# A change to a kernel

A Trainium2 kernel in raw Bass. Each change is traced through the code before it is run; then its result is given, and at the end why.

## The inputs

The reference program's inputs, by name, type and shape:

~~~text
L0_attn_a_x: float32 [2, 1024, 128]
L0_attn_a_w_qkv: float32 [384, 128]
L0_attn_a_w_proj: float32 [128, 128]
L0_attn_a_b_proj: float32 [128]
L0_attn_a_lambda_q1: float32 [4]
L0_attn_a_lambda_k1: float32 [4]
L0_attn_a_lambda_q2: float32 [4]
L0_attn_a_lambda_k2: float32 [4]
L0_attn_a_sub_norm_w: float32 [8]
L0_attn_b_Wq: float32 [128, 128]
L0_attn_b_Wk: float32 [128, 128]
L0_attn_b_Wv: float32 [128, 128]
L0_attn_b_Wo: float32 [128, 128]
L0_attn_b_bo: float32 [128]
L0_ffn_centroids: float32 [64, 128]
L0_ffn_expert_biases: float32 [64]
L0_ffn_Ws_up: float32 [128, 64]
L0_ffn_Ws_down: float32 [64, 128]
L0_ffn_W_up: float32 [64, 128, 64]
L0_ffn_W_down: float32 [64, 64, 128]
~~~

## The kernel

This version passes the check below. Parts that the changes do not touch are left out, as marked.

~~~python
from contextlib import ExitStack
import numpy as np
import concourse.bass as bass
from concourse import mybir
F32 = mybir.dt.float32
F32R = mybir.dt.float32r
BF16 = mybir.dt.bfloat16
ALU = mybir.AluOpType
ACT = mybir.ActivationFunctionType
AX_X = mybir.AxisListType.X
P = 128
BATCH, SEQ, DIM = 2, 1024, 128
NT = BATCH * SEQ // P
TB = SEQ // P
TOK = BATCH * SEQ
BANK = 512
NCH = TOK // BANK
LN_EPS = 1e-5
HEADS_A = 16
HD_A = DIM // HEADS_A // 2
SUBS = 2 * HEADS_A
R = 4
GPB = SUBS // R
NG = BATCH * GPB
VD = 2 * HD_A
SCALE_A = HD_A ** -0.5
LAMBDA_INIT = 0.8 - 0.6 * float(np.exp(-0.3 * 0))
EPS_A = 1e-5
Q_SLOTS = (0, 0, 0, 1, 1, 2)
K_SLOTS = (0, 1, 2, 0, 1, 0)
SHIFT_ROW = HD_A * len(Q_SLOTS)
STRIP = 32
QPG = 2 * TB
NQ = NG * QPG
LEAD = 20
BODY = 2 * QPG
HEAD_Q = 4
LOOPS = (NQ - BODY) // BODY
PRING = 4
HEADS_B = 16
HD_B = DIM // HEADS_B
SCALE_B = float(1.0 / np.sqrt(HD_B))
S0 = HEADS_B
S1 = SEQ // S0
E, F, TOPK = 64, 64, 8
PAIRS = E // 2
UNITS = PAIRS + 1
LAG = 3
def max_pass_items():
    index = {}
    for g in range(-LEAD, NQ + 4):
        for key in quad_items(g):
            index[key] = len(index)
    return index
def quad_items(g):
    items = []
    if 0 <= g + LEAD < NQ:
        items.append(("max", g + LEAD, 0))
    if (g + 3) % QPG == 0 and 0 <= (g + 3) // QPG < NG:
        items.append(("shift", (g + 3) // QPG))
    if g >= 10 and (g - 10) % TB == 0 and (g - 10) // TB < 2 * NG:
        items.append(("out", (g - 10) // TB // 2, (g - 10) // TB % 2))
    if 0 <= g + LEAD < NQ:
        items.append(("max", g + LEAD, 1))
    return items
ITEM = max_pass_items()
ITEMS_PER_BODY = 2 * BODY + 2 + 4
def ring_order(names):
    return {n: i for i, n in enumerate(names)}
A_ITEM = ring_order(
# ... lines 71 to 76 left out
D_ITEM = ring_order(
    [("qk", j, c) for c in range(NCH) for j in range(2)] + [("proj", c) for c in range(NCH)]
    + [("aff", 0, h) for h in range(2)] + [("out_b", c) for c in range(NCH)] + [("aff", 1, h) for h in range(2)])
def hybrid_layer(nc, x, w_qkv, w_proj, b_proj, lam_q1, lam_k1, lam_q2, lam_k2, sub_w,
                 w_q, w_k, w_v, w_o, b_o, cent, e_bias, ws_up, ws_down, w_up, w_down, out):
    ctx = ExitStack()
    with ctx:
        names = [0]
        def sb(name, shape, dt=F32, where=ctx):
            return where.enter_context(nc.sbuf_tensor(name, shape, dt))
        def sem(name):
            return ctx.enter_context(nc.semaphore(name))
        X = sb("X", [P, NT, DIM])
        XC = sb("XC", [P, NT, DIM])
        SQ = sb("SQ", [P, NT, DIM])
        XT = sb("XT", [P, TOK])
        ln_s = sb("ln_s", [P, NT]); ln_m = sb("ln_m", [P, NT]); ln_v = sb("ln_v", [P, NT])
        ln_sd = sb("ln_sd", [P, NT]); ln_r = sb("ln_r", [P, NT]); ln_t = sb("ln_t", [P, NT])
        WUH = sb("WUH", [P, E * F], F32R); WUL = sb("WUL", [P, E * F], F32R)
        WDH = sb("WDH", [P, PAIRS * DIM], F32R); WDL = sb("WDL", [P, PAIRS * DIM], F32R)
        WSUH = sb("WSUH", [P, P], F32R); WSUL = sb("WSUL", [P, P], F32R)
        WSDH = sb("WSDH", [P, DIM], F32R); WSDL = sb("WSDL", [P, DIM], F32R)
        SEL = sb("SEL", [P, PAIRS * P], F32R)
        ident = sb("ident", [P, P]); identb = sb("identb", [P, P], BF16)
        WQKV = sb("WQKV", [P, 3, DIM]); WPRJ = sb("WPRJ", [P, DIM]); CENT = sb("CENT", [E, DIM])
        WT = sb("WT", [P, 4, DIM])
        CT = sb("CT", [P, E]); WVT = sb("WVT", [P, DIM])
        T8 = sb("T8", [P, HD_B]); H16 = sb("H16", [P, HEADS_B])
        BLK = sb("BLK", [P, DIM])
        WB = sb("WB", [P, 4, DIM])
        BPROJ = sb("BPROJ", [P, DIM]); BO = sb("BO", [P, DIM]); EBIAS = sb("EBIAS", [P, E])
        SUBW = sb("SUBW", [P, VD])
        LAM = sb("LAM", [P, 4, HD_A]); lam_p = sb("lam_p", [P, 2, HD_A]); lam_s = sb("lam_s", [P, 2])
        lam_e = sb("lam_e", [P, 2]); neg_lam = sb("neg_lam", [P, 1])
        VALL = sb("VALL", [P, NG, TB, 2 * VD])
        prep = ExitStack()
        RAWU = sb("RAWU", [P, E * F], where=prep); RAWD = sb("RAWD", [P, PAIRS * DIM], where=prep)
        PARTS = sb("PARTS", [P, 3, 2, TOK], BF16, where=prep)
        R1 = sb("R1", [P, 2, BANK], where=prep)
        SELF = SQ
        RAWSU = sb("RAWSU", [P, P], where=prep); RAWSD = sb("RAWSD", [P, DIM], where=prep)
        ZEROS = sb("ZEROS", [P, SEQ], BF16, where=prep); ONES = sb("ONES", [P, SEQ], BF16, where=prep)
        prep.close()
        attn = ExitStack()
        PR = sb("PR", [P, PRING, R, BANK], where=attn)
        QA = sb("QA", [P, 2, SEQ], BF16, where=attn); KA = sb("KA", [P, 2, SEQ], BF16, where=attn)
        QB = sb("QB", [P, 2, SEQ], BF16, where=attn); KB = sb("KB", [P, 2, SEQ], BF16, where=attn)
        OTS = sb("OTS", [P, 2, BANK], where=attn)
        VG = sb("VG", [P, 2, TB, 2, STRIP], where=attn)
        NEGMAX = sb("NEGMAX", [P, 2, R * TB], where=attn); SHR = sb("SHR", [P, R * TB], where=attn)
        SHP = sb("SHP", [P, 2, 3 * R * TB], BF16, where=attn)
        SHT = sb("SHT", [3 * R * TB, 2, P], BF16, where=attn)
        ZERO = sb("ZERO", [P, R * TB], where=attn)
        RD = sb("RD", [P, 4 * R], where=attn); TM = sb("TM", [P, 4 * R, VD], where=attn)
        O = sb("O", [P, NG, TB, 2 * VD], where=attn)
        rms_s = sb("rms_s", [P, NG * TB * 2], where=attn); rms_sd = sb("rms_sd", [P, NG * TB * 2], where=attn)
        rms_r = sb("rms_r", [P, NG * TB * 2], where=attn); rms_t = sb("rms_t", [P, NG * TB * 2], where=attn)
        attn.close()
        bctx = ExitStack()
        GRAM = sb("GRAM", [P, BATCH, DIM], where=bctx); GK = sb("GK", [P, BATCH, DIM], where=bctx)
        QK = sb("QK", [P, BATCH, DIM], where=bctx); QKR = sb("QKR", [P, BATCH * HEADS_B], where=bctx)
        EN = sb("EN", [P, BATCH, HEADS_B], where=bctx); en_m = sb("en_m", [P, BATCH], where=bctx)
        en_s = sb("en_s", [P, BATCH], where=bctx); en_r = sb("en_r", [P, BATCH], where=bctx)
        MIXT = sb("MIXT", [P, BATCH, DIM], where=bctx); MIX = sb("MIX", [P, BATCH, DIM], where=bctx)
        VMIX = sb("VMIX", [P, BATCH, DIM], where=bctx)
        VP = sb("VP", [P, BATCH, S0, S1], where=bctx); RT = sb("RT", [P, BATCH, SEQ], where=bctx)
        bctx.close()
        XH = sb("XH", [P, TOK], F32R); XL = sb("XL", [P, TOK], F32R)
        CWT = sb("CWT", [P, TOK], F32R)
        AFF = sb("AFF", [P, NT, E]); BI = sb("BI", [P, NT, E]); BR = sb("BR", [P, NT, E])
        EX, CH = AFF, SQ
        CWH = sb("CWH", [P, NT, E], F32R); CWL = sb("CWL", [P, NT, E], F32R)
        top8 = sb("top8", [P, NT, TOPK]); wsum = sb("wsum", [P, NT]); wrec = sb("wrec", [P, NT])
        SI = sb("SI", [P, 3, BANK]); HF = sb("HF", [P, 3, BANK])
        HH = sb("HH", [P, 3, BANK], F32R); HL = sb("HL", [P, 3, BANK], F32R)
        YS = sb("YS", [P, BANK])
        PS = ctx.enter_context(nc.psum_tensor("PS", [P, 8, BANK], F32))
        q_stack = nc.dram_tensor("q_stack", (NG, R, STRIP, SEQ), BF16, kind="Internal").ap()
        k_stack = nc.dram_tensor("k_stack", (NG, R, STRIP, SEQ), BF16, kind="Internal").ap()
        mixed_d = nc.dram_tensor("mixed_d", (BATCH, S0, HEADS_B, HD_B, S1), F32, kind="Internal").ap()
        shift_d = nc.dram_tensor("shift_d", (2, 3, R, SEQ), BF16, kind="Internal").ap()
        ld_x, ld_w, ld_mix, ld_exp, ld_b = (sem(n) for n in ("ld_x", "ld_w", "ld_mix", "ld_exp", "ld_b"))
        ident_ok, identb_ok, const_ok, sel_f, sel_r = (sem(n) for n in ("ident_ok", "identb_ok", "const_ok", "sel_f", "sel_r"))
        a_full, a_free, d_full, d_free = (sem(n) for n in ("a_full", "a_free", "d_full", "d_free"))
        dve_step = sem("dve_step")
        pool_step = sem("pool_step")
        xc_ok, sq_ok, ve_ok, sd_ok, xn_ok = (sem(n) for n in ("xc_ok", "sq_ok", "ve_ok", "sd_ok", "xn_ok"))
        lam_in, lam_exp = sem("lam_in"), sem("lam_exp")
        qk_hi, qk_r1, qk_mid, qk_lo = (sem(n) for n in ("qk_hi", "qk_r1", "qk_mid", "qk_lo"))
        st_w = [sem(f"st_w{b}") for b in range(BATCH)]
        w_hi, w_lo = sem("w_hi"), sem("w_lo")
        xb_ok = sem("xb_ok")
        qa_ld = [sem(f"qa_ld{u}") for u in range(2)]
        kb_ld = [sem(f"kb_ld{u}") for u in range(2)]
        m_full, m_free, s_full, p_ready = (sem(n) for n in ("m_full", "m_free", "s_full", "p_ready"))
        av_done, o_evac, o_done, v_cp = (sem(n) for n in ("av_done", "o_evac", "o_done", "v_cp"))
        rd_ok = sem("rd_ok")
        sh_split, sh_w, sh_r = sem("sh_split"), sem("sh_w"), sem("sh_r")
        rms_sq, rms_ve, rms_sq2, rms_on = (sem(n) for n in ("rms_sq", "rms_ve", "rms_sq2", "rms_on"))
        xh_ok, xl_ok = sem("xh_ok"), sem("xl_ok")
        aff_ok, ex_ok, ch_ok = sem("aff_ok"), sem("ex_ok"), sem("ch_ok")
        z_full, silu_ok, c_full, hf_ok = (sem(n) for n in ("z_full", "silu_ok", "c_full", "hf_ok"))
        hh_ok, hl_ok, down_ok = sem("hh_ok"), sem("hl_ok"), sem("down_ok")
        y_evac, t_full, t_done = sem("y_evac"), sem("t_full"), sem("t_done")
        blk_ok, b_pe, b_dve, b_exp = (sem(n) for n in ("blk_ok", "b_pe", "b_dve", "b_exp"))
        mix_w = [sem(f"mix_w{b}") for b in range(BATCH)]
        mix_r = [sem(f"mix_r{b}") for b in range(BATCH)]
        stored = sem("stored")
        block = ctx.enter_context(nc.Block())
        @block.sync
        def _(sp):
# ... lines 188 to 197 left out
            for b in range(BATCH):
                sp.wait_ge(qk_mid, 4 * (b + 1))
                sp.wait_ge(qk_lo, 4 * (b + 1))
                if b == 0:
                    sp.wait_ge(const_ok, 2)
                gs = slice(b * GPB, (b + 1) * GPB)
                for j, (stack, slots) in enumerate(((q_stack, Q_SLOTS), (k_stack, K_SLOTS))):
                    def rows(lo):
                        return stack[gs, :, lo:lo + HD_A, :].rearrange("g r d n -> (g r) d n")
                    for c, part in enumerate(slots):
                        sp.dma_start(rows(HD_A * c), PARTS[:, part, j, b * SEQ:(b + 1) * SEQ]).then_inc(st_w[b], 16)
                    fill = ZEROS if j == 0 else ONES
                    sp.dma_start(rows(SHIFT_ROW), fill[:]).then_inc(st_w[b], 16)
                    sp.dma_start(rows(SHIFT_ROW + HD_A), ZEROS[:]).then_inc(st_w[b], 16)
            def load(tiles, u, g, done):
                for b in range(BATCH):
                    sp.wait_ge(st_w[b], STW)
                for t, stack, there in zip(tiles, (q_stack, k_stack), done):
                    src = stack[bass.ds(g, 1), :, :, :].rearrange("o r s n -> (o r s) n")
                    sp.dma_start(t[:, u, :], src).then_inc(there, 16)
            STW = 16 * 2 * (len(Q_SLOTS) + 2)
            load((QA, KA), 0, 0, (qa_ld[0], qa_ld[0]))
            load((QB, KB), 0, 0, (sh_w, kb_ld[0]))
            load((QA, KA), 1, 1, (qa_ld[1], qa_ld[1]))
            def shift_rows(i, s):
                u = s % 2
                sp.wait_ge(m_free, i * ITEMS_PER_BODY + (ITEM["shift", s] + 1))
                sp.dma_start(shift_d[u].rearrange("a r (t n) -> (a r t) n", n=P), SHT[:, u, :]).then_inc(sh_w, 16)
                sp.wait_ge(sh_w, i * 64 + 32 * (s + 1))
                for r in range(R):
                    lo = STRIP * r + SHIFT_ROW
                    sp.dma_start(QB[lo:lo + 3, u, :], shift_d[u, :, r, :]).then_inc(sh_r, 16)
            def group_loads(i, s, more=True):
                u = s % 2
                if s >= 2:
                    sp.wait_ge(s_full, i * (R * BODY) + R * QPG * (s - 1))
                if s:
                    load((QB, KB), u, i * 2 + s, (sh_w, kb_ld[u]))
                shift_rows(i, s)
                if more:
                    sp.wait_ge(m_full, i * ITEMS_PER_BODY + (ITEM["max", QPG * s + QPG - 1, 1] + 1))
                    load((QA, KA), u, i * 2 + (s + 2), (qa_ld[u], qa_ld[u]))
            group_loads(0, 0)
            group_loads(0, 1)
            with sp.Fori(0, NG // 2 - 2) as i:
                for s in (2, 3):
                    group_loads(i, s)
            for s in (NG - 2, NG - 1):
                group_loads(0, s, False)
            for b in range(BATCH):
# ... lines 248 to 258 left out
        def _(pool):
            nsteps = [0]
            def link(ins):
                nsteps[0] += 1
                ins.then_inc(pool_step, 1)
                pool.wait_ge(pool_step, nsteps[0])
# ... lines 265 to 268 left out
            pool.dma_start(RAWD[:].rearrange("p (j d) -> p j d", d=DIM),
                           w_down.rearrange("(j e) f d -> (e f) j d", e=2)).then_inc(ld_exp, 16)
            link(nc.gpsimd.memset(RAWSU[:], 0.0))
            link(nc.gpsimd.memset(RAWSD[:], 0.0))
            pool.dma_start(RAWSU[:, 0:F], ws_up).then_inc(ld_exp, 16)
            pool.dma_start(RAWSD[0:F, :], ws_down).then_inc(ld_exp, 16)
            for j, w in enumerate((w_q, w_k, w_v, w_o)):
                pool.dma_start(WB[:, j, :], w).then_inc(ld_b, 16)
            pool.wait_ge(ident_ok, 1)
            nc.gpsimd.tensor_copy(identb[:], ident[:]).then_inc(identb_ok, 1)
            nc.gpsimd.memset(ZEROS[:], 0.0).then_inc(const_ok, 1)
            nc.gpsimd.memset(ONES[:], 1.0).then_inc(const_ok, 1)
            pool.wait_ge(ld_mix, 16 * 8)
            pool.wait_ge(xc_ok, 1)
            nc.gpsimd.tensor_tensor(X[:], X[:], BPROJ[:].unsqueeze(1).to_broadcast([P, NT, DIM]), op=ALU.add).then_inc(xb_ok, 1)
            pool.wait_ge(sq_ok, 1)
            pool.wait_ge(ve_ok, 1)
            for h in range(2):
                sel = SELF[:].rearrange("p t c -> p (t c)").rearrange("p (j e f) -> p j e f", e=2, f=F)
                if h:
                    pool.wait_ge(sel_r, 1)
                link(nc.gpsimd.memset(SELF[:], 0.0))
                for base in (0, -E):
                    ins = nc.gpsimd.affine_select(out=sel, in_=sel, compare_op=ALU.not_equal, fill=1.0,
                                                  base=base - h * PAIRS, pattern=[[-2, PAIRS // 2], [-1, 2], [0, F]],
                                                  channel_multiplier=1)
                    if base == 0:
                        link(ins)
                ins.then_inc(sel_f, 1)
            pool.wait_ge(w_lo, 4)
            for b in range(BATCH):
                pool.wait_ge(st_w[b], 16 * 2 * (len(Q_SLOTS) + 2))
            link(nc.gpsimd.memset(ZERO[:], 0.0))
            link(nc.gpsimd.memset(VG[:], 0.0))
            link(nc.gpsimd.memset(VG[:, :, :, :, VD:VD + 1], 1.0))
            def values(u, g):
                pool.wait_ge(a_free, A_ITEM["va", NCH - 1] + 1)
                nc.gpsimd.tensor_copy(
                    VG[:, u, :, :, 0:VD],
                    VALL[:, bass.ds(g, 1), :, :].rearrange("p o t (h d) -> p (o t) h d", d=VD)).then_inc(v_cp, 1)
            def shift_parts(i, s):
                pool.wait_ge(m_free, i * ITEMS_PER_BODY + (ITEM["max", QPG * s + QPG - 1, 1] + 1))
                u, w = s % 2, R * TB
                nc.gpsimd.tensor_tensor(SHP[:, u, 0:w], NEGMAX[:, u, :], ZERO[:], op=ALU.add).then_inc(sh_split, 1)
                pool.wait_ge(sh_split, i * 8 + (4 * s + 1))
                nc.gpsimd.tensor_tensor(SHR[:], NEGMAX[:, u, :], SHP[:, u, 0:w], op=ALU.subtract).then_inc(sh_split, 1)
                pool.wait_ge(sh_split, i * 8 + (4 * s + 2))
                nc.gpsimd.tensor_tensor(SHP[:, u, w:2 * w], SHR[:], ZERO[:], op=ALU.add).then_inc(sh_split, 1)
                pool.wait_ge(sh_split, i * 8 + (4 * s + 3))
                nc.gpsimd.tensor_tensor(SHP[:, u, 2 * w:3 * w], SHR[:], SHP[:, u, w:2 * w], op=ALU.subtract).then_inc(sh_split, 1)
                pool.wait_ge(sh_split, i * 8 + (4 * s + 4))
            values(0, 0)
# ... lines 321 to 328 left out
            pool.wait_ge(xc_ok, 3)
            nc.gpsimd.tensor_tensor(X[:], X[:], BO[:].unsqueeze(1).to_broadcast([P, NT, DIM]), op=ALU.add).then_inc(xb_ok, 1)
        @block.scalar
        def _(act):
            def evac(key, dst, src):
                n = A_ITEM[key]
                act.wait_ge(a_full, n + 1)
                nc.scalar.activation(dst, src(n % 4), ACT.Copy).then_inc(a_free, 1)
            def ln_squares(k):
                act.wait_ge(xc_ok, k + 1)
                nc.scalar.activation(SQ[:], XC[:], ACT.Square).then_inc(sq_ok, 1)
            def ln_root(k):
                act.wait_ge(ve_ok, k + 1)
                nc.scalar.activation(ln_sd[:], ln_v[:], ACT.Sqrt).then_inc(sd_ok, 1)
            def ln_transposed(k):
                for c in range(NCH):
                    evac(("xT", k, c), XT[:, c * BANK:(c + 1) * BANK], lambda n: PS[:, n, :])
# ... lines 346 to 355 left out
            for c in range(NCH):
                for j in range(2):
                    n, cols = D_ITEM["qk", j, c], slice(c * BANK, (c + 1) * BANK)
                    act.wait_ge(d_full, n + 1)
                    nc.scalar.activation(PARTS[:, 0, j, cols], PS[:, 4 + n % 4, :], ACT.Copy).then_inc(qk_hi, 1)
                    act.wait_ge(qk_r1, n + 1)
                    nc.scalar.activation(PARTS[:, 1, j, cols], R1[:, n % 2, :], ACT.Copy).then_inc(qk_mid, 1)
            for c in range(NCH):
                b, h = c // 2, c % 2
                evac(("va", c), VALL[:, b * GPB:(b + 1) * GPB, h * 4:(h + 1) * 4, :].rearrange("p g t v -> p t g v"),
                     lambda n: PS[:, n, :].rearrange("p (t g v) -> p t g v", t=4, g=GPB))
            act.wait_ge(ld_exp, 64)
            for dst, src in ((WUH, RAWU), (WDH, RAWD), (WSUH, RAWSU), (WSDH, RAWSD)):
                nc.scalar.activation(dst[:], src[:], ACT.Copy).then_inc(w_hi, 1)
            for h in range(2):
                act.wait_ge(sel_f, h + 1)
                half = PAIRS // 2 * P
                nc.scalar.activation(SEL[:, h * half:(h + 1) * half], SELF[:].rearrange("p t c -> p (t c)"), ACT.Copy).then_inc(sel_r, 1)
            act.wait_ge(w_lo, 4)
            for b in range(BATCH):
                act.wait_ge(st_w[b], 16 * 2 * (len(Q_SLOTS) + 2))
            def exp_quad(i, s):
                g = i * BODY + s
                if s >= HEAD_Q:
                    act.wait_ge(av_done, g - (PRING - 1))
                for r in range(R):
                    n = R * s + r
                    act.wait_ge(s_full, g * R + (r + 1))
                    nc.scalar.activation(PR[:, s % PRING, r, :], PS[:, 4 + n % 3, :], ACT.Exp, scale=SCALE_A).then_inc(p_ready, 1)
                    if r == 1 and s >= 9 and (s - 9) % TB == 0:
                        evac_out(i, s)
            def evac_out(i, s):
                g, half = (s - 9) // QPG, (s - 9) // TB % 2
                act.wait_ge(av_done, i * BODY + (s - 1))
                before = ITEM["out", g - 1, half] + 1 if g else ITEM["out", g + 1, half] + 1 - ITEMS_PER_BODY
                assert before > 0
                act.wait_ge(m_full, i * ITEMS_PER_BODY + before)
                nc.scalar.activation(OTS[:, half, :], PS[:, 7, :], ACT.Copy).then_inc(o_evac, 1)
            for s in range(HEAD_Q):
                exp_quad(0, s)
            with act.Fori(0, LOOPS) as i:
                for s in range(HEAD_Q, HEAD_Q + BODY):
                    exp_quad(i, s)
            for s in range(NQ - BODY + HEAD_Q, NQ):
                exp_quad(0, s)
            evac_out(0, NQ + 1)
            act.wait_ge(o_done, 2 * NG + 1)
            nc.scalar.activation(SQ[:].rearrange("p t c -> p (t c)"), O[:].rearrange("p g t v -> p (g t v)"), ACT.Square).then_inc(rms_sq, 1)
            act.wait_ge(rms_ve, 1)
            nc.scalar.activation(rms_sd[:], rms_s[:], ACT.Sqrt).then_inc(rms_sq2, 1)
            for c in range(NCH):
                evac(("oT", c), XT[:, c * BANK:(c + 1) * BANK], lambda n: PS[:, n, :])
            def experts(k):
                ln_squares(2 * k + 1)
                ln_root(2 * k + 1)
                ln_transposed(2 * k + 1)
                act.wait_ge(a_free, A_ITEM["xT", 2 * k + 1, NCH - 1] + 1)
                nc.scalar.activation(XH[:], XT[:], ACT.Copy).then_inc(xh_ok, 1)
                act.wait_ge(aff_ok, 2 * (k + 1))
                nc.scalar.activation(EX[:], AFF[:], ACT.Exp, scale=-1.0).then_inc(ex_ok, 1)
                for c in range(NCH):
                    evac(("cwT", k, c), CWT[:, c * BANK:(c + 1) * BANK], lambda n: PS[:, n, :])
                def high(base, hbase, j):
                    if j >= 3:
                        act.wait_ge(down_ok, base + (j - 2))
                    if j < PAIRS:
                        act.wait_ge(hf_ok, hbase + (j + 1))
                    else:
                        act.wait_ge(silu_ok, base + (j + 1))
                    nc.scalar.activation(HH[:, j % 3, :], HF[:, j % 3, :], ACT.Copy).then_inc(hh_ok, 1)
# ... lines 426 to 452 left out
        def _(dve):
            nsteps = [0]
            def link(ins):
                nsteps[0] += 1
                ins.then_inc(dve_step, 1)
                dve.wait_ge(dve_step, nsteps[0])
            def newton(r, t, v):
                link(nc.vector.tensor_tensor(t, r, r, op=ALU.mult))
                link(nc.vector.tensor_tensor(t, t, v, op=ALU.mult))
                link(nc.vector.tensor_scalar(t, t, -0.5, 1.5, ALU.mult, ALU.add))
                link(nc.vector.tensor_tensor(r, r, t, op=ALU.mult))
            def layernorm(k):
                link(nc.vector.tensor_reduce(ln_s[:], X[:], axis=AX_X, op=ALU.add))
                link(nc.vector.tensor_scalar(ln_m[:], ln_s[:], 1.0 / DIM, None, ALU.mult))
                nc.vector.tensor_tensor(XC[:], X[:], ln_m[:].unsqueeze(2).to_broadcast([P, NT, DIM]), op=ALU.subtract).then_inc(xc_ok, 1)
                dve.wait_ge(sq_ok, k + 1)
                link(nc.vector.tensor_reduce(ln_s[:], SQ[:], axis=AX_X, op=ALU.add))
# ... lines 470 to 490 left out
            for c in range(NCH):
                for j in range(2):
                    n, cols = D_ITEM["qk", j, c], slice(c * BANK, (c + 1) * BANK)
                    dve.wait_ge(qk_hi, n + 1)
                    nc.vector.tensor_tensor(R1[:, n % 2, :], PS[:, 4 + n % 4, :], PARTS[:, 0, j, cols], op=ALU.subtract).then_inc(qk_r1, 1)
                    dve.wait_ge(qk_r1, n + 1)
                    dve.wait_ge(qk_mid, n + 1)
                    nc.vector.tensor_tensor(PARTS[:, 2, j, cols], R1[:, n % 2, :], PARTS[:, 1, j, cols], op=ALU.subtract).then_inc(qk_lo, 1)
                    dve.wait_ge(qk_lo, n + 1)
            for n, (dst, src, hi) in enumerate(((WUL, RAWU, WUH), (WDL, RAWD, WDH), (WSUL, RAWSU, WSUH), (WSDL, RAWSD, WSDH))):
                dve.wait_ge(w_hi, n + 1)
                nc.vector.tensor_tensor(dst[:], src[:], hi[:].bitcast(F32), op=ALU.subtract).then_inc(w_lo, 1)
            for b in range(BATCH):
                dve.wait_ge(st_w[b], 16 * 2 * (len(Q_SLOTS) + 2))
            dve.wait_ge(w_lo, 4)
            nc.vector.memset(TM[:], 0.0).then_inc(o_done, 1)
            def slot(it):
                return 2 * (it % 2)
            def max_quad(i, s):
                at = i * ITEMS_PER_BODY
                for key in quad_items(s):
# ... lines 512 to 514 left out
                    if key[0] == "max":
                        ga, a = key[1] // QPG, 2 * (key[1] % QPG) + key[2]
                        if a == 0 and (ga >= 2):
                            dve.wait_ge(sh_split, i * 8 + 4 * (ga - 1))
                        nc.vector.tensor_reduce(NEGMAX[:, ga % 2, a:a + 1], PS[:, e:e + 2, :].rearrange("p b n -> p (b n)"),
                                                axis=AX_X, op=ALU.max, negate=True).then_inc(m_free, 1)
                    elif key[0] == "shift":
                        ga = key[1]
                        if ga >= 2:
                            dve.wait_ge(sh_w, i * 64 + 32 * (ga - 1))
                        nc.vector.tensor_copy(SHT[:, ga % 2, :], PS[0:3 * R * TB, e, 0:P // 2].bitcast(BF16)).then_inc(m_free, 1)
                    else:
                        gg, half = key[1], key[2]
# ... lines 528 to 530 left out
                        ob = i * 8 + 2 * n
                        nc.vector.reciprocal(RD[:], rows[:, :, VD]).then_inc(rd_ok, 1)
                        dve.wait_ge(rd_ok, ob + 1)
                        second = RD[:].rearrange("p (m s) -> p m s", s=2)[:, :, 1]
                        nc.vector.tensor_scalar(second, second, neg_lam[:], None, ALU.mult).then_inc(rd_ok, 1)
                        dve.wait_ge(rd_ok, ob + 2)
                        nc.vector.tensor_tensor(TM[:], rows[:, :, 0:VD], RD[:].unsqueeze(2).to_broadcast([P, 4 * R, VD]),
                                                op=ALU.mult).then_inc(m_free, 1)
# ... lines 539 to 548 left out
            for s in range(NQ - BODY + HEAD_Q, NQ + 4):
                max_quad(0, s)
            dve.wait_ge(rms_sq, 1)
            flat = SQ[:].rearrange("p t c -> p (t c)").rearrange("p (m v) -> p m v", v=VD)
            link(nc.vector.tensor_reduce(rms_s[:], flat, axis=AX_X, op=ALU.add))
            nc.vector.tensor_scalar(rms_s[:], rms_s[:], 1.0 / VD, EPS_A, ALU.mult, ALU.add).then_inc(rms_ve, 1)
            dve.wait_ge(rms_sq2, 1)
            link(nc.vector.reciprocal(rms_r[:], rms_sd[:]))
            newton(rms_r[:], rms_t[:], rms_s[:])
            link(nc.vector.tensor_scalar(rms_r[:], rms_r[:], 1.0 - LAMBDA_INIT, None, ALU.mult))
            heads = O[:].rearrange("p g t (h v) -> p (g t h) v", v=VD)
            link(nc.vector.tensor_tensor(heads, heads, rms_r[:].unsqueeze(2).to_broadcast([P, NG * TB * 2, VD]), op=ALU.mult))
            link(nc.vector.tensor_tensor(heads, heads, SUBW[:].unsqueeze(1).to_broadcast([P, NG * TB * 2, VD]), op=ALU.mult))
            for b in range(BATCH):
                nc.vector.tensor_copy(
                    XC[:, b * TB:(b + 1) * TB, :].rearrange("p t (g v) -> p t g v", v=2 * VD),
                    O[:, b * GPB:(b + 1) * GPB, :, :].rearrange("p g t v -> p t g v")).then_inc(rms_on, 1)
            dve.wait_ge(xb_ok, 1)
            for c in range(NCH):
# ... lines 568 to 571 left out
            def experts(k):
                layernorm(2 * k + 1)
                for h in range(2):
                    n, half = D_ITEM["aff", k, h], slice(8 * h, 8 * h + 8)
                    dve.wait_ge(d_full, n + 1)
                    src = PS[:, 4 + n % 4, :].rearrange("p (t e) -> p t e", e=E)
                    nc.vector.tensor_copy(AFF[:, half, :], src).then_inc(aff_ok, 1)
                    nc.vector.tensor_tensor(BI[:, half, :], src, EBIAS[:].unsqueeze(1).to_broadcast([P, 8, E]), op=ALU.add).then_inc(d_free, 1)
                dve.wait_ge(d_free, D_ITEM["aff", k, 1] - 2 * NCH + 1)
                for t in range(NT):
# ... lines 582 to 599 left out
                dve.wait_ge(xh_ok, k + 1)
                nc.vector.tensor_tensor(XL[:], XT[:], XH[:].bitcast(F32), op=ALU.subtract).then_inc(xl_ok, 1)
                def low(base, hbase, j):
                    if j >= 3:
                        dve.wait_ge(down_ok, base + (j - 2))
                    dve.wait_ge(hh_ok, base + (j + 1))
                    nc.vector.tensor_tensor(HL[:, j % 3, :], HF[:, j % 3, :], HH[:, j % 3, :].bitcast(F32),
                                            op=ALU.subtract).then_inc(hl_ok, 1)
# ... lines 608 to 629 left out
            def step(n, ins):
                ins.then_inc(b_dve, 1)
                dve.wait_ge(b_dve, n)
# ... lines 633 to 667 left out
        def _(pe):
            mm = nc.tensor.matmul
            def ring(key, items, full, free, put):
                n = items[key]
                if n >= 4:
                    pe.wait_ge(free, n - 3)
                put((0 if items is A_ITEM else 4) + n % 4).then_inc(full, 1)
            def transposes(tiles):
                def put(n):
                    for j, t in enumerate(tiles):
                        last = nc.tensor.transpose(PS[:, n, j * P:j * P + t.shape[0]], t, ident[0:t.shape[0], 0:t.shape[0]])
                    return last
                return put
            def ln_transposed(k):
                for c in range(NCH):
                    pe.wait_ge(xn_ok, NCH * k + c + 1)
                    ring(("xT", k, c), A_ITEM, a_full, a_free, transposes([XC[:, 4 * c + j, :] for j in range(4)]))
# ... lines 685 to 688 left out
            def centroids(n):
                nc.tensor.transpose(PS[:, n, 0:E], CENT[:], ident[0:E, 0:E])
                return nc.tensor.transpose(PS[:, n, E:E + DIM], WB[:, 2, :], ident[:])
            ring("centT", A_ITEM, a_full, a_free, centroids)
            ln_transposed(0)
            def chunk(w, c):
                return lambda n: mm(PS[:, n, :], w, XT[:, c * BANK:(c + 1) * BANK], start=True, stop=True)
            def tokens(src, w, c):
                def put(n):
                    for j in range(4):
                        t = 4 * c + j
                        last = mm(PS[:, n, j * P:(j + 1) * P], src[:, t * P:(t + 1) * P], w, start=True, stop=True)
                    return last
                return put
# ... lines 703 to 711 left out
            def m_items(i, which):
                at = i * ITEMS_PER_BODY
                for key in which:
                    it = ITEM[key]
                    e = 2 * (it % 2)
                    if it >= 2:
                        pe.wait_ge(m_free, at + (it - 1))
                    if key[0] == "max":
                        ga, a = key[1] // QPG, 2 * (key[1] % QPG) + key[2]
                        r, nt, u = a // TB, a % TB, ga % 2
                        if a == 0:
                            pe.wait_ge(qa_ld[u], i * 32 + 32 * (ga // 2 + 1))
                        rows = slice(STRIP * r, STRIP * (r + 1))
                        for h in range(2):
                            last = mm(PS[:, e + h, :], QA[rows, u, nt * P:(nt + 1) * P], KA[rows, u, h * BANK:(h + 1) * BANK],
                                      start=True, stop=True)
                    elif key[0] == "shift":
                        ga = key[1]
                        pe.wait_ge(sh_split, i * 8 + 4 * (ga + 1))
                        last = nc.tensor.transpose(PS[0:3 * R * TB, e, 0:P // 2].bitcast(BF16), SHP[:, ga % 2, :], identb[:])
                    else:
                        gg, half = key[1], key[2]
                        pe.wait_ge(o_evac, i * 4 + 2 * gg + half + 1)
                        for j in range(4):
                            last = nc.tensor.transpose(PS[:, e, j * P:(j + 1) * P], OTS[:, half, j * P:(j + 1) * P], ident[:])
                    last.then_inc(m_full, 1)
            def scores(i, s, r):
                g, n, q = i * BODY + s, R * s + r, s % QPG
                half, mt, u = q // TB, q % TB, s // QPG % 2
                if q == 0 and r == 0:
                    grp = s // QPG
                    pe.wait_ge(kb_ld[u], i * 16 + 16 * (grp // 2 + 1))
                    pe.wait_ge(sh_r, i * 128 + 64 * (grp + 1))
                if n >= 3:
                    pe.wait_ge(p_ready, g * R + (r - 1 if n in (R * HEAD_Q, R * HEAD_Q + 1) else r - 2))
                rows = slice(STRIP * r, STRIP * (r + 1))
                mm(PS[:, 4 + n % 3, :], KB[rows, u, mt * P:(mt + 1) * P], QB[rows, u, half * BANK:(half + 1) * BANK],
                   start=True, stop=True).then_inc(s_full, 1)
            def weighted_values(i, s):
                g, q = i * BODY + s, s % QPG
                mt, u = q % TB, s // QPG % 2
                pe.wait_ge(p_ready, g * R + R)
                if q == 0:
                    pe.wait_ge(v_cp, i * 2 + s // QPG + 1)
                if mt == 0 and s:
                    pe.wait_ge(o_evac, i * 4 + s // TB)
                for r in range(R):
                    last = mm(PS[STRIP * r:STRIP * (r + 1), 7, :], VG[:, u, mt, r // 2, :], PR[:, s % PRING, r, :],
                              start=mt == 0, stop=mt == TB - 1)
                last.then_inc(av_done, 1)
            def quad(i, s, with_scores=True):
                items = quad_items(s)
                cut = (len(items) + 1) // 2
                if with_scores:
                    scores(i, s, 0)
                    scores(i, s, 1)
                m_items(i, items[:cut])
                if with_scores:
                    scores(i, s, 2)
                    scores(i, s, 3)
                m_items(i, items[cut:])
# ... lines 773 to 791 left out
            for c in range(NCH):
                pe.wait_ge(a_free, A_ITEM["oT", c] + 1)
                tokens(XT, WT[:, 3, :], c)(4 + D_ITEM["proj", c] % 4).then_inc(d_full, 1)
            def split3(dst, ah, al, bh, bl, first, last):
                mm(dst, ah, bh, start=first, stop=False)
                mm(dst, ah, bl, start=False, stop=False)
                return mm(dst, al, bh, start=False, stop=last)
            def experts(k):
                ln_transposed(2 * k + 1)
                for h in range(2):
# ... lines 802 to 805 left out
                    for j in range(8):
                        t = 8 * h + j
                        last = mm(PS[:, 4 + n % 4, j * E:(j + 1) * E], XT[:, t * P:(t + 1) * P], CT[:], start=True, stop=True)
                    last.then_inc(d_full, 1)
                for c in range(NCH):
                    pe.wait_ge(ch_ok, k + 1)
# ... lines 812 to 816 left out
                with pe.Fori(0, NCH) as c:
                    base, hbase = c * UNITS + k * NCH * UNITS, c * PAIRS + k * NCH * PAIRS
                    cols = bass.ds(c * BANK, BANK)
                    for j in range(UNITS + LAG):
# ... lines 821 to 825 left out
                        if j < PAIRS:
                            if j >= 2:
                                pe.wait_ge(hf_ok, hbase + (j - 1))
                            mm(PS[:, 3 + j % 2, :], SEL[:, j * P:(j + 1) * P], CWT[:, cols], start=True, stop=True).then_inc(c_full, 1)
                        if j >= LAG:
                            d = j - LAG
# ... lines 832 to 837 left out
                    for j in range(4):
                        last = nc.tensor.transpose(PS[:, 6, j * P:(j + 1) * P], YS[:, j * P:(j + 1) * P], ident[:])
                    last.then_inc(t_full, 1)
            experts(0)
            two = slice(0, BATCH * DIM)
            ln_transposed(2)
            for b in range(BATCH):
                for j in range(TB):
                    t = XC[:, b * TB + j, :]
                    last = mm(PS[:, 4, b * DIM:(b + 1) * DIM], t, t, start=j == 0, stop=j == TB - 1)
            last.then_inc(b_pe, 1)
            pe.wait_ge(b_dve, 1)
            for b in range(BATCH):
                last = mm(PS[:, 5, b * DIM:(b + 1) * DIM], GRAM[:, b, :], WB[:, 1, :], start=True, stop=True)
            last.then_inc(b_pe, 1)
            pe.wait_ge(b_dve, 2)
            mm(PS[:, 6, two], WB[:, 0, :], GK[:].rearrange("p b c -> p (b c)"), start=True, stop=True).then_inc(b_pe, 1)
            pe.wait_ge(b_dve, 3)
            pe.wait_ge(blk_ok, 1)
            mm(PS[:, 7, 0:BATCH * HEADS_B], BLK[:], QKR[:], start=True, stop=True).then_inc(b_pe, 1)
            pe.wait_ge(b_dve, 5)
            for b in range(BATCH):
                last = nc.tensor.transpose(PS[:, 4, b * DIM:(b + 1) * DIM], MIXT[:, b, :], ident[:])
            last.then_inc(b_pe, 1)
            pe.wait_ge(b_dve, 6)
            mm(PS[:, 5, two], WVT[:], MIX[:].rearrange("p b c -> p (b c)"), start=True, stop=True).then_inc(b_pe, 1)
            pe.wait_ge(b_dve, 7)
            for c in range(NCH):
# ... lines 866 to 871 left out
_INS = ["L0_attn_a_x", "L0_attn_a_w_qkv", "L0_attn_a_w_proj", "L0_attn_a_b_proj", "L0_attn_a_lambda_q1",
# ... lines 873 to 875 left out
_OUTS = [((BATCH, SEQ, DIM), "float32")]
def kernel(**inputs):
# ... lines 878 to 883 left out
    for name in _INS:
        a = _np.ascontiguousarray(inputs[name])
        arrays[f"in_{name}_dram"] = a
        args.append(nc.dram_tensor(f"in_{name}_dram", a.shape, _mybir.dt.from_np(a.dtype), kind="ExternalInput").ap())
    for i, (shape, dtype) in enumerate(_OUTS):
        dt = _mybir.dt.from_np(_np.dtype(dtype))
        args.append(nc.dram_tensor(f"out_{i}_dram", shape, dt, kind="ExternalOutput").ap())
# ... lines 891 to 894 left out
~~~

## The check

Each version is built for the chip and then run in the instruction-level simulator with its race detector on. The run must end, and the outputs must be finite and agree with the reference within bounds. A version can fail by a data race, a semaphore race, a deadlock, NaN or inf, wrong values, a read of memory that it has not written, or a refusal by the build. The simulator fills memory that was never written with NaN and refuses most reads of bytes that still belong to an earlier tile.

## Change 1, to the kernel above

~~~diff
--- before.py
+++ after.py
@@ -108,7 +108,8 @@
         SUBW = sb("SUBW", [P, VD])
         LAM = sb("LAM", [P, 4, HD_A]); lam_p = sb("lam_p", [P, 2, HD_A]); lam_s = sb("lam_s", [P, 2])
         lam_e = sb("lam_e", [P, 2]); neg_lam = sb("neg_lam", [P, 1])
-        VALL = sb("VALL", [P, NG, TB, 2 * VD])
+        VALL = XC[:].rearrange("p t c -> p (t c)").rearrange("p (g t v) -> p g t v", g=NG, t=TB)
+        O = XT[:].rearrange("p (g t v) -> p g t v", g=NG, t=TB)
         prep = ExitStack()
         RAWU = sb("RAWU", [P, E * F], where=prep); RAWD = sb("RAWD", [P, PAIRS * DIM], where=prep)
         PARTS = sb("PARTS", [P, 3, 2, TOK], BF16, where=prep)
@@ -119,19 +120,19 @@
         prep.close()
         attn = ExitStack()
         PR = sb("PR", [P, PRING, R, BANK], where=attn)
-        QA = sb("QA", [P, 2, SEQ], BF16, where=attn); KA = sb("KA", [P, 2, SEQ], BF16, where=attn)
-        QB = sb("QB", [P, 2, SEQ], BF16, where=attn); KB = sb("KB", [P, 2, SEQ], BF16, where=attn)
+        KB = sb("KB", [P, 2, R, SEQ], BF16, where=attn)
+        QB = sb("QB", [P, 2, SEQ], BF16, where=attn)
+        VG = sb("VG", [P, 2, TB, 2, STRIP], where=attn)
         OTS = sb("OTS", [P, 2, BANK], where=attn)
-        VG = sb("VG", [P, 2, TB, 2, STRIP], where=attn)
-        NEGMAX = sb("NEGMAX", [P, 2, R * TB], where=attn); SHR = sb("SHR", [P, R * TB], where=attn)
         SHP = sb("SHP", [P, 2, 3 * R * TB], BF16, where=attn)
         SHT = sb("SHT", [3 * R * TB, 2, P], BF16, where=attn)
+        QA = sb("QA", [P, 2, R, SEQ], BF16, where=attn)
+        KA = sb("KA", [P, 2, SEQ], BF16, where=attn)
+        NEGMAX = sb("NEGMAX", [P, 2, R * TB], where=attn); SHR = sb("SHR", [P, R * TB], where=attn)
         ZERO = sb("ZERO", [P, R * TB], where=attn)
         RD = sb("RD", [P, 4 * R], where=attn); TM = sb("TM", [P, 4 * R, VD], where=attn)
-        O = sb("O", [P, NG, TB, 2 * VD], where=attn)
-        rms_s = sb("rms_s", [P, NG * TB * 2], where=attn); rms_sd = sb("rms_sd", [P, NG * TB * 2], where=attn)
-        rms_r = sb("rms_r", [P, NG * TB * 2], where=attn); rms_t = sb("rms_t", [P, NG * TB * 2], where=attn)
         attn.close()
+        rms_s, rms_sd, rms_r, rms_t = (PR[:, 0, j, 0:NG * TB * 2] for j in range(4))
         bctx = ExitStack()
         GRAM = sb("GRAM", [P, BATCH, DIM], where=bctx); GK = sb("GK", [P, BATCH, DIM], where=bctx)
         QK = sb("QK", [P, BATCH, DIM], where=bctx); QKR = sb("QKR", [P, BATCH * HEADS_B], where=bctx)
@@ -170,7 +171,7 @@
         kb_ld = [sem(f"kb_ld{u}") for u in range(2)]
         m_full, m_free, s_full, p_ready = (sem(n) for n in ("m_full", "m_free", "s_full", "p_ready"))
         av_done, o_evac, o_done, v_cp = (sem(n) for n in ("av_done", "o_evac", "o_done", "v_cp"))
-        rd_ok = sem("rd_ok")
+        rd_ok, zeroed = sem("rd_ok"), sem("zeroed")
         sh_split, sh_w, sh_r = sem("sh_split"), sem("sh_w"), sem("sh_r")
         rms_sq, rms_ve, rms_sq2, rms_on = (sem(n) for n in ("rms_sq", "rms_ve", "rms_sq2", "rms_on"))
         xh_ok, xl_ok = sem("xh_ok"), sem("xl_ok")
@@ -209,16 +210,26 @@
                     fill = ZEROS if j == 0 else ONES
                     sp.dma_start(rows(SHIFT_ROW), fill[:]).then_inc(st_w[b], 16)
                     sp.dma_start(rows(SHIFT_ROW + HD_A), ZEROS[:]).then_inc(st_w[b], 16)
-            def load(tiles, u, g, done):
-                for b in range(BATCH):
+            def load(stack, tile, u, g, there):
+                if not isinstance(g, int) or g in (0, GPB):
+                    b = 0 if isinstance(g, int) and g < GPB else 1
                     sp.wait_ge(st_w[b], STW)
-                for t, stack, there in zip(tiles, (q_stack, k_stack), done):
+                if tile is QB or tile is KA:
                     src = stack[bass.ds(g, 1), :, :, :].rearrange("o r s n -> (o r s) n")
-                    sp.dma_start(t[:, u, :], src).then_inc(there, 16)
+                    sp.dma_start(tile[:, u, :], src).then_inc(there, 16)
+                    return
+                for r in range(R):
+                    src = stack[bass.ds(g, 1), r, :, :].rearrange("o s n -> (o s) n")
+                    sp.dma_start(tile[STRIP * r:STRIP * (r + 1), u, r, :], src).then_inc(there, 16)
             STW = 16 * 2 * (len(Q_SLOTS) + 2)
-            load((QA, KA), 0, 0, (qa_ld[0], qa_ld[0]))
-            load((QB, KB), 0, 0, (sh_w, kb_ld[0]))
-            load((QA, KA), 1, 1, (qa_ld[1], qa_ld[1]))
+            sp.wait_ge(zeroed, 1)
+            for u in range(2):
+                load(q_stack, QA, u, u, qa_ld[u])
+                load(k_stack, KA, u, u, qa_ld[u])
+            sp.wait_ge(st_w[1], STW)
+            sp.wait_ge(zeroed, 2)
+            load(q_stack, QB, 0, 0, sh_w)
+            load(k_stack, KB, 0, 0, kb_ld[0])
             def shift_rows(i, s):
                 u = s % 2
                 sp.wait_ge(m_free, i * ITEMS_PER_BODY + (ITEM["shift", s] + 1))
@@ -232,11 +243,13 @@
                 if s >= 2:
                     sp.wait_ge(s_full, i * (R * BODY) + R * QPG * (s - 1))
                 if s:
-                    load((QB, KB), u, i * 2 + s, (sh_w, kb_ld[u]))
+                    load(q_stack, QB, u, i * 2 + s, sh_w)
+                    load(k_stack, KB, u, i * 2 + s, kb_ld[u])
                 shift_rows(i, s)
                 if more:
                     sp.wait_ge(m_full, i * ITEMS_PER_BODY + (ITEM["max", QPG * s + QPG - 1, 1] + 1))
-                    load((QA, KA), u, i * 2 + (s + 2), (qa_ld[u], qa_ld[u]))
+                    load(q_stack, QA, u, i * 2 + (s + 2), qa_ld[u])
+                    load(k_stack, KA, u, i * 2 + (s + 2), qa_ld[u])
             group_loads(0, 0)
             group_loads(0, 1)
             with sp.Fori(0, NG // 2 - 2) as i:
@@ -278,6 +291,7 @@
             nc.gpsimd.tensor_copy(identb[:], ident[:]).then_inc(identb_ok, 1)
             nc.gpsimd.memset(ZEROS[:], 0.0).then_inc(const_ok, 1)
             nc.gpsimd.memset(ONES[:], 1.0).then_inc(const_ok, 1)
+            nc.gpsimd.memset(QA[:].bitcast(F32), 0.0).then_inc(zeroed, 1)
             pool.wait_ge(ld_mix, 16 * 8)
             pool.wait_ge(xc_ok, 1)
             nc.gpsimd.tensor_tensor(X[:], X[:], BPROJ[:].unsqueeze(1).to_broadcast([P, NT, DIM]), op=ALU.add).then_inc(xb_ok, 1)
@@ -298,6 +312,7 @@
             pool.wait_ge(w_lo, 4)
             for b in range(BATCH):
                 pool.wait_ge(st_w[b], 16 * 2 * (len(Q_SLOTS) + 2))
+            nc.gpsimd.memset(KB[:].bitcast(F32), 0.0).then_inc(zeroed, 1)
             link(nc.gpsimd.memset(ZERO[:], 0.0))
             link(nc.gpsimd.memset(VG[:], 0.0))
             link(nc.gpsimd.memset(VG[:, :, :, :, VD:VD + 1], 1.0))
@@ -400,7 +415,7 @@
                 exp_quad(0, s)
             evac_out(0, NQ + 1)
             act.wait_ge(o_done, 2 * NG + 1)
-            nc.scalar.activation(SQ[:].rearrange("p t c -> p (t c)"), O[:].rearrange("p g t v -> p (g t v)"), ACT.Square).then_inc(rms_sq, 1)
+            nc.scalar.activation(SQ[:].rearrange("p t c -> p (t c)"), O.rearrange("p g t v -> p (g t v)"), ACT.Square).then_inc(rms_sq, 1)
             act.wait_ge(rms_ve, 1)
             nc.scalar.activation(rms_sd[:], rms_s[:], ACT.Sqrt).then_inc(rms_sq2, 1)
             for c in range(NCH):
@@ -500,9 +515,6 @@
             for n, (dst, src, hi) in enumerate(((WUL, RAWU, WUH), (WDL, RAWD, WDH), (WSUL, RAWSU, WSUH), (WSDL, RAWSD, WSDH))):
                 dve.wait_ge(w_hi, n + 1)
                 nc.vector.tensor_tensor(dst[:], src[:], hi[:].bitcast(F32), op=ALU.subtract).then_inc(w_lo, 1)
-            for b in range(BATCH):
-                dve.wait_ge(st_w[b], 16 * 2 * (len(Q_SLOTS) + 2))
-            dve.wait_ge(w_lo, 4)
             nc.vector.memset(TM[:], 0.0).then_inc(o_done, 1)
             def slot(it):
                 return 2 * (it % 2)
@@ -556,7 +568,7 @@
             link(nc.vector.reciprocal(rms_r[:], rms_sd[:]))
             newton(rms_r[:], rms_t[:], rms_s[:])
             link(nc.vector.tensor_scalar(rms_r[:], rms_r[:], 1.0 - LAMBDA_INIT, None, ALU.mult))
-            heads = O[:].rearrange("p g t (h v) -> p (g t h) v", v=VD)
+            heads = O.rearrange("p g t (h v) -> p (g t h) v", v=VD)
             link(nc.vector.tensor_tensor(heads, heads, rms_r[:].unsqueeze(2).to_broadcast([P, NG * TB * 2, VD]), op=ALU.mult))
             link(nc.vector.tensor_tensor(heads, heads, SUBW[:].unsqueeze(1).to_broadcast([P, NG * TB * 2, VD]), op=ALU.mult))
             for b in range(BATCH):
@@ -720,10 +732,9 @@
                         ga, a = key[1] // QPG, 2 * (key[1] % QPG) + key[2]
                         r, nt, u = a // TB, a % TB, ga % 2
                         if a == 0:
-                            pe.wait_ge(qa_ld[u], i * 32 + 32 * (ga // 2 + 1))
-                        rows = slice(STRIP * r, STRIP * (r + 1))
+                            pe.wait_ge(qa_ld[u], i * (16 * (R + 1)) + 16 * (R + 1) * (ga // 2 + 1))
                         for h in range(2):
-                            last = mm(PS[:, e + h, :], QA[rows, u, nt * P:(nt + 1) * P], KA[rows, u, h * BANK:(h + 1) * BANK],
+                            last = mm(PS[:, e + h, :], QA[:, u, r, nt * P:(nt + 1) * P], KA[:, u, h * BANK:(h + 1) * BANK],
                                       start=True, stop=True)
                     elif key[0] == "shift":
                         ga = key[1]
@@ -740,12 +751,11 @@
                 half, mt, u = q // TB, q % TB, s // QPG % 2
                 if q == 0 and r == 0:
                     grp = s // QPG
-                    pe.wait_ge(kb_ld[u], i * 16 + 16 * (grp // 2 + 1))
+                    pe.wait_ge(kb_ld[u], i * (16 * R) + 16 * R * (grp // 2 + 1))
                     pe.wait_ge(sh_r, i * 128 + 64 * (grp + 1))
                 if n >= 3:
                     pe.wait_ge(p_ready, g * R + (r - 1 if n in (R * HEAD_Q, R * HEAD_Q + 1) else r - 2))
-                rows = slice(STRIP * r, STRIP * (r + 1))
-                mm(PS[:, 4 + n % 3, :], KB[rows, u, mt * P:(mt + 1) * P], QB[rows, u, half * BANK:(half + 1) * BANK],
+                mm(PS[:, 4 + n % 3, :], KB[:, u, r, mt * P:(mt + 1) * P], QB[:, u, half * BANK:(half + 1) * BANK],
                    start=True, stop=True).then_inc(s_full, 1)
             def weighted_values(i, s):
                 g, q = i * BODY + s, s % QPG
~~~

### Trace

1. The hunks in order.
- `VALL` becomes a view of `XC`, and `O` a view of `XT`.
- The attention scope is laid out again. `KB` and `QA` gain an axis of R = 4, the order changes, `O` and the four `rms_*` tensors leave, and the latter become views of `PR[:, 0, j, ...]`.
- Semaphore `zeroed` is new.
- `load` is split per tensor. It issues four strip DMAs for `QA` and `KB` and one for `QB` and `KA`, with narrower `st_w` waits.
- The preloads and `group_loads` follow the new signature.
- GpSimd gains `memset(QA)` after the `ONES` memset, and `memset(KB)` after the `st_w` waits.
- `O[:]` becomes `O` in two places.
- DVE loses its `st_w` and `w_lo` waits before `memset(TM)`.
- PE uses full 128-row operands for max and scores, with new `qa_ld` and `kb_ld` counts.

2. `VALL` over `XC`: NT·DIM = 2048 fp32 elements, and NG·TB·2·VD = 16·8·16 = 2048, so the shapes agree. Its writers are the ACT `va` evacuations. Those come after PE reads `XC` in the `xT` transposes and after the chunks that use `XT`. The next printed write of `XC` is the RMS copy. By then the last `values` copy has fed `weighted_values` through `v_cp`, whose output passes `av_done`, `o_evac` and `o_done`. That closes on the chain ending at `act.wait_ge(o_done, 2 * NG + 1)`.

3. `O` over `XT`: `XT` is last read by the PE `va` matmuls. The first `O` write needs an "out" item, which needs `v_cp`, and `values` waits for `a_free` past the last `va`. The `oT` evacuations write `XT` again after `rms_on`. The `O` write lines themselves are left out, so nothing further is claimed there.

4. `rms_*` over `PR[:, 0, ...]`: each takes 16·8·2 = 256 elements of a 512-element row. `rms_s` is first written after `rms_sq`, which follows `o_done` 33, so every `PR` reader has finished.

5. New load counts. One group costs `qa_ld[u]` 4·16 + 16 = 80 = 16·(R+1), as PE waits. For groups 0 and 2 the waits are 80 and 160, and one loop trip adds 80. `kb_ld` gets 64 per group, as `16 * R` says. `sh_w` still takes 16 from `QB` and 16 from the shift store, so 32 per group holds. The counts agree.

6. Full-row operands need zeros off the diagonal strips. `QA` is zeroed before `sp.wait_ge(zeroed, 1)` releases its loads, and `KB` before `zeroed` 2. The strip DMAs write only strip r of block r, so the other blocks stay zero. `bitcast(F32)` covers a whole number of words. Both products remain sums over one strip.

7. The early `QA` memset raises an address question: `attn` is allocated after `prep.close()`, so the two scopes share a base. Is `QA` clear of everything that prep still uses? Prep in bytes from the base:
- `RAWU` 0 to 16384, `RAWD` to 32768
- `PARTS` (3·2·2048·2 = 24576) to 57344
- `R1` to 61440
- `RAWSU` to 61952, `RAWSD` to 62464
- `ZEROS` to 64512, `ONES` to 66560

8. The new attention scope:
- `PR` (4·4·512·4) 0 to 32768
- `KB` (2·4·1024·2 = 16384) to 49152
- `QB` to 53248
- `VG` (2·8·2·32·4 = 4096) to 57344
- `OTS` to 61440
- `SHP` (2·96·2 = 384) to 61824
- `SHT` (2·128·2 = 512) to 62336
- `QA` (16384) 62336 to 78720
- `KA` to 82816

`QA` thus starts 4224 bytes below the end of prep. It covers the last 128 bytes of `RAWSD` and all of `ZEROS` and `ONES`.

9. Who orders these? GpSimd runs `memset(ZEROS[:], 0.0).then_inc(const_ok, 1)`, `memset(ONES[:], 1.0).then_inc(const_ok, 1)`, then at once `memset(QA[:].bitcast(F32), 0.0).then_inc(zeroed, 1)`. SP waits `const_ok` 2, a value met before the `QA` memset finishes, and issues `sp.dma_start(rows(SHIFT_ROW), fill[:])` reading `ONES` and `ZEROS`. Its wait on `zeroed` comes only after both batches' fills. Does another wait give the order? SP's other waits here are `qk_mid` and `qk_lo`, fed by ACT and DVE from the q/k chunks. The printed GpSimd increments after the `QA` memset are `xb_ok` and later ones, and the printed `xb_ok` wait on DVE comes after attention. No printed edge orders the memset with those reads.

10. A second pair: `pool.dma_start(RAWSD[0:F, :], ws_down).then_inc(ld_exp, 16)` writes 61952 to 62464. The `QA` memset writes from 62336, with only `pool.wait_ge(ident_ok, 1)` and no `ld_exp` wait between. The DMA and the engine write are unordered on 128 bytes of partitions 0 to 63. ACT reads `RAWSD` later, after `ld_exp` 64, also with no edge to the memset.

11. A third pair: `load(q_stack, QA, 0, 0, ...)` waits only for `st_w[0]`, and group 1 adds no wait. Batch 1's fill DMAs may still be reading `ZEROS` and `ONES` at 62464 to 66560, inside `QA[:, 0]` (62336 to 70528). The Trainium skill's DMA page says two DMAs through one engine or queue are not ordered and only the completion semaphore orders them. `st_w[1]` is waited for after these loads.

12. Values, if the memset simply lands first: `ONES` holds zeros, so k_stack's shift rows, at SHIFT_ROW, lose their ones and the max subtraction disappears. That damage lies behind the race.

13. The removed DVE waits: `NEGMAX` ends at 83072, `SHR` 83200, `ZERO` 83328, `RD` 83392, and `TM` follows. All lie past 66560, so for these tensors that removal alone harms nothing. `KB`'s memset over `PARTS` sits behind both `st_w` waits, and `QB`'s load sits behind `st_w[1]`.

14. Weighing: counts, views and zero blocks hold. The overlap of `QA` with `ZEROS`, `ONES` and the tail of `RAWSD` gives conflicting accesses with no edge on any schedule, from early in the preparation. The lost ones would give wrong values only afterwards. The forecast is a data race, reported first on the early `QA` memset or the loads into `QA`.

Verdict before the run: it fails with a data race (chance of passing: 4 in 100).

### Result

The version failed with a data race.

~~~text
RaceCondition: Single-core race (core 0)
WRITE(QA) without proper synchronization with prior op WRITE(RAWSD) that updates ld_exp to 64, but this WRITE only waited on ld_exp >= 0. The prior op is SDMA packets on SWDGE queue 0 (qPoolDynamic) engines 0,1,2,3,4,5,6,7,8,9,10,11,12,13,14,15 (#3 on engine 0).
Prior Instruction I-384 :  PL DMACopy out=[dt.float32@RAWSD_set:[[128, 64], [1, 128]]] in=[dt.float32@in_L0_ffn_Ws_down_dram_set:[[128, 64], [1, 128]]] queue=qPoolDynamic mode=Copy oob_is_err=True cce_op=AluOpType.bypass single_packet=False ant_dge_precooked=False  update:S[ld_exp]+=16
Current Instruction I-393 :  PL Memset out=[dt.float32@QA_set:[[4096, 128], [1, 4096]]] mode=Const constant=0  update:S[zeroed]++1
~~~

## Trying a fix

Step 10 found it: the message's prior I-384 is the `RAWSD` load raising `ld_exp` to 64, and current I-393 is the early `QA` memset, which waited for `ld_exp` 0. Steps 9 and 11 add two more pairs under the same overlap.

~~~diff
--- before.py
+++ after.py
@@ -292,5 +292,4 @@
             nc.gpsimd.memset(ZEROS[:], 0.0).then_inc(const_ok, 1)
             nc.gpsimd.memset(ONES[:], 1.0).then_inc(const_ok, 1)
-            nc.gpsimd.memset(QA[:].bitcast(F32), 0.0).then_inc(zeroed, 1)
             pool.wait_ge(ld_mix, 16 * 8)
             pool.wait_ge(xc_ok, 1)
@@ -313,4 +312,5 @@
             for b in range(BATCH):
                 pool.wait_ge(st_w[b], 16 * 2 * (len(Q_SLOTS) + 2))
+            nc.gpsimd.memset(QA[:].bitcast(F32), 0.0).then_inc(zeroed, 1)
             nc.gpsimd.memset(KB[:].bitcast(F32), 0.0).then_inc(zeroed, 1)
             link(nc.gpsimd.memset(ZERO[:], 0.0))
~~~

After `w_lo` 4 and both `st_w` waits, every use of `RAWSD`, `ZEROS` and `ONES` is past. SP's `zeroed` 1 wait then also holds the `QA` loads behind batch 1's fills. The order of the two increments, the counts and the space total stay as they were, and no wait before the memset depends on it. The remaining risk is a fault in the new views or left-out lines that the race hid. Chance of passing: 84 in 100.

The patched version passed the check.

The run bears out that moving the one memset ends the reported race, and nothing else failed the check; the patched version was not run on a chip. The patch cures the fault, since the overlap stays but is now ordered. It gives up the early zeroing: the first `QA` and `KA` loads now wait, through `zeroed`, for both batches' stores and `w_lo`.

## Why change 1 failed

The rule that decides comes from the Trainium skill's DMA page: a DMA's data has landed only once its full semaphore count has arrived, so the memset's place after the load in GpSimd's program protects nothing.

Before the change, GpSimd's first printed write into `attn` came after `w_lo` 4 and both `st_w` waits, and `load` waited for both batches.

A chip would be harmed (not run). The memset can zero columns 96 to 127 of the loaded weights, and it follows the `ONES` memset on the same engine, over the same bytes.

The trace in hindsight. The forecast was right. Step 8 decided it, with the sum that puts `QA` at 62336 to 78720, and step 10 named the very pair in the message. The offsets, the 4224-byte overlap and the counts of 80, 64 and 32 all recount.

Steps 2 and 3 leaned partly on left-out lines (the issue of the `va` matmuls, the `O` writes, the wait for `rms_on`). Step 9 searched only printed edges. Step 11's reason is too broad: within one ring of one DMA engine a later write does come after an earlier read. Its pair stays open because nothing orders the two DMAs across the engines over which their packets may be spread. The message confirms step 10 only. The `ZEROS` and `ONES` races of steps 9 and 11 and the lost ones of step 12 were not reported by a run of their own, but the code supports them. The patched version orders all three pairs with the one moved line.

To carry over. When a buffer in a reused scope gets an early write, add up both scopes in bytes and compare it with every earlier tensor still being loaded or read. Then look, on each overlap, for a chain of waits that orders the two accesses. A DMA load counts as done at its full semaphore count, not at its place in the program, even when the same engine issued it.
